# A change to a kernel

A Trainium2 kernel in raw Bass. Each change is traced through the code before it is run; then its result is given, and at the end why.

## The inputs

The reference program's inputs, by name, type and shape:

~~~text
x: float32 [384, 1024]
src: int32 [12288]
dst: int32 [12288]
edge_type_5: int32 [12288]
L0_gnn_edge_type_weights: float32 [4]
L0_gnn_wq: float32 [1024, 1024]
L0_gnn_bq: float32 [1024]
L0_gnn_wk: float32 [1024, 1024]
L0_gnn_bk: float32 [1024]
L0_gnn_wv: float32 [1024, 1024]
L0_gnn_bv: float32 [1024]
L0_gnn_wiq: float32 [1024, 1024]
L0_gnn_biq: float32 [1024]
L0_gnn_wik: float32 [1024, 1024]
L0_gnn_bik: float32 [1024]
L0_gnn_wiv: float32 [1024, 1024]
L0_gnn_biv: float32 [1024]
L0_gnn_wo: float32 [1024, 1024]
L0_gnn_bo: float32 [1024]
L0_mix_wq: float32 [1024, 1024]
L0_mix_wk: float32 [1024, 1024]
L0_mix_wv: float32 [1024, 1024]
L0_mix_wo: float32 [1024, 1024]
L0_mix_bo: float32 [1024]
L0_ffn_expert_sel: float32 [32, 1024]
L0_ffn_keys: float32 [32, 1024, 512]
L0_ffn_values: float32 [32, 512, 1024]
~~~

## The kernel

This version passes the check below. Parts that the changes do not touch are left out, as marked.

~~~python
from contextlib import ExitStack
import concourse.bass as bass
from concourse import mybir
F32 = mybir.dt.float32
FR = mybir.dt.float32r
BF16 = mybir.dt.bfloat16
F16 = mybir.dt.float16
I32 = mybir.dt.int32
U32 = mybir.dt.uint32
ACT = mybir.ActivationFunctionType
ALU = mybir.AluOpType
AX_X = mybir.AxisListType.X
P = 128
N = 384
NT = N // P
D = 1024
DC = D // P
H = 16
HD = D // H
E = 12288
EC = E // P
LAYERS = EC // 2
NE = 32
ES = 512
EF = ES // P
TOPK = 4
HALF = 512
SLOTS_MAX = (N * TOPK) // P + NE - 1
PAIRS_MIN, PAIRS_MAX = NE // 2, (SLOTS_MAX + 1) // 2
SLOTS = 2 * PAIRS_MAX + 1
FAR = 4096.0
NEG = -1.0e30
EPS_LN = 1e-5
EPS_MIX = 1e-6
RAW = 4
SUB = 4
RING = 5
XRAW = 8
XSUB = 8
XLEAD = 4
LEAD = 3
PROJ = [("mq", "F"), ("mk", "T"), ("mv", "T"), ("v", "F"), ("mo", "T"), ("q", "F"), ("v2", "T"),
        ("k", "F"), ("q2", "F"), ("k2", "F"), ("o", "T")]
CHUNKS = 4 * len(PROJ)
SUBS = 2 * CHUNKS
COLS = ["bq", "bk", "bv", "biq", "bik"]
CONSTS_AT = [("ident", P), ("after", P), ("ones", P), ("pair", P), ("iota", N), ("layer", EC), ("own", 2 * NT), ("first", NE)]
N_CONST = 6
N_ROWS = 3
# ... lines 50 to 55 left out
    jobs, bank, signalled, sub, at = {}, 0, 0, 0, 0
# ... lines 57 to 63 left out
        jobs[n] = dict(set=at % 2, first=bank, signals=signalled, banks=banks, sub=sub, sub_end=sub + subs, kind=kind.get(base), base=base,
                       half=int(n[-1]) if n[-1].isdigit() else 0)
# ... lines 66 to 75 left out
def gps_layer_kernel(nc, x, edges, etw, W, cols, rows, selT, keys, values, C, xt_dram, out):
    jobs, order = plan_jobs()
    assert jobs["o1"]["sub_end"] == SUBS
    ctx = ExitStack()
    with ctx:
        def sb(name, shape, dt):
            return ctx.enter_context(nc.sbuf_tensor(name, shape, dt))
        def sem(name):
            return ctx.enter_context(nc.semaphore(name))
        arena0 = (nc.sbuf_base + 31) // 32 * 32
        arena = sb("arena", [P, 3 * 6144 + 3 * 3072 + 32 + NT * N + D], F32)
        def at(name, shape, dt, off):
            return nc.alloc_sbuf_tensor_at(name, shape, dt, offset=arena0 + off)
        KB = 1024
        A0, A1, A2, F0, F1, F2 = 0, 24 * KB, 48 * KB, 72 * KB, 84 * KB, 96 * KB
        MASK = 108 * KB + 128
        BIV = MASK + NT * N * 4
        xnh, xnl = at("xnh", [P, DC, N], FR, A0), at("xnl", [P, DC, N], FR, A0 + 12 * KB)
        mah, mal = at("mah", [P, DC, N], FR, A1), at("mal", [P, DC, N], FR, A1 + 12 * KB)
        mbh, mbl = at("mbh", [P, DC, N], FR, A2), at("mbl", [P, DC, N], FR, A2 + 12 * KB)
        xn = at("xn", [P, NT, D], F32, F0)
# ... lines 97 to 113 left out
        wh_x = [at(f"wh_x{r}", [P, 2, HALF], FR, A0 + 8 * KB * r)[:, :, :] for r in range(3)]
        wl_x = [at(f"wl_x{r}", [P, 2, HALF], FR, A0 + 8 * KB * r + 4 * KB)[:, :, :] for r in range(3)]
# ... lines 116 to 121 left out
        xt = at("xt", [P, NT, D], F32, F0)
        xtT = at("xtT", [P, DC, N], F32, F1)
# ... lines 124 to 137 left out
        logit = at("logit", [NE, N], F32, route + 21 * KB)
# ... lines 139 to 145 left out
        wh = sb("wh", [P, SUB, 2, HALF], FR)
        wl = sb("wl", [P, SUB, 2, HALF], FR)
# ... lines 148 to 159 left out
        ident, after, ones = cst["ident"], cst["after"], cst["ones"]
        col = sb("col", [P, len(COLS), DC], F32)
        sel = sb("sel", [P, DC, NE], F32)
# ... lines 163 to 169 left out
        mv2 = sb("mv2", [P, NT, 4], F32)
# ... lines 171 to 175 left out
        ps = [ctx.enter_context(nc.psum_tensor(f"ps{b}", [P, 512], F32)) for b in range(8)]
# ... lines 177 to 181 left out
        s_lo = sem("s_lo")
        s_used = sem("s_used")
        s_bank = sem("s_bank")
        s_free = sem("s_free")
# ... lines 186 to 191 left out
        s_xn = sem("s_xn")
# ... lines 193 to 205 left out
        s_xt = sem("s_xt")
# ... lines 207 to 210 left out
        s_lg = sem("s_lg")
        s_lga = sem("s_lga")
# ... lines 213 to 230 left out
        att_units = H * NT
        att_free = jobs["att"]["first"]
        elu_banks = []
        def attention_act(act):
            units = H * NT
            for t in range(units + 7):
# ... lines 237 to 244 left out
                if 0 <= u < units:
# ... lines 246 to 249 left out
                    nc.scalar.activation(pT[:, h % 2, :, n * P:(n + 1) * P],
                                         ps[3 + u % 3][:, 0:N].rearrange("p (c n) -> p c n", n=P), ACT.Copy).then_inc(s_pt, 1)
                u = t - 6
                if u >= 0 and u % NT == NT - 1:
                    h = u // NT
                    r = slice(HD * (h % 2), HD * (h % 2) + HD)
                    act.wait_ge(s_pv, h + 1)
                    nc.scalar.activation(mbh[r, h // 2, :], ps[6 + h % 2][r, 0:N], ACT.Copy).then_inc(s_oh_hi, 1)
        def edge_mask(link, t, stage):
            code_t = mask[:, t, :]
# ... lines 260 to 302 left out
        def attention_pe(pe):
            units = H * NT
            pe.wait_ge(s_free, att_free)
            for t in range(units + 6):
# ... lines 307 to 321 left out
                u = t - 5
                if u >= 0 and u % NT == NT - 1:
                    h = u // NT
                    pe.wait_ge(s_pt, u + 1)
                    if h >= 2:
                        pe.wait_ge(s_o, h - 1)
                    for c in range(NT):
                        last = nc.tensor.matmul(ps[6 + h % 2][:, 0:N], v2[:, c, (h // 2) * P:(h // 2 + 1) * P], pT[:, h % 2, c, :],
                                                start=(c == 0), stop=(c == NT - 1))
                    last.then_inc(s_pv, 1)
        block = ctx.enter_context(nc.Block())
        def bank_filled(eng, j, b):
            if b == j["banks"] - 1 and j["sub_end"] > j["sub"]:
                eng.wait_ge(s_used, j["sub_end"])
            elif b == j["banks"] - 1 and j["base"] == "edge":
                eng.wait_ge(s_ohu, (j["half"] + 1) * LAYERS)
            else:
                eng.wait_ge(s_bank, j["signals"] + b + 1)
        def split_early(name):
            k = order.index(name)
            return k + 1 == len(order) or jobs[order[k + 1]]["kind"] is not None
        def load_done(c):
            return 16 * (c // RAW + 1)
        raw_of = [raw[:, r, :, :] for r in range(RAW)] + [t[:, :, :] for t in raw_x]
        wh_of = [wh[:, r, :, :] for r in range(SUB)] + wh_x
        wl_of = [wl[:, r, :, :] for r in range(SUB)] + wl_x
        def x_load_done(c, j):
            r = c % XRAW
            return 16 * ((CHUNKS // RAW if r < RAW else 0) + c // XRAW + 1) + 16 * j
        @block.sync
        def _(sp):
            for t in range(NT):
                sp.dma_start(acc[:, t, :], x[t * P:(t + 1) * P, :]).then_inc(s_x[t], 16)
            sp.wait_ge(s_const, 16 * N_CONST)
            for c in range(CHUNKS):
                if c >= RAW:
                    sp.wait_ge(s_lo, 2 * (c - RAW + 1))
                n = PROJ[c // 4][0]
                sp.dma_start(raw[:, c % RAW, :, :], W[n][c % 4]).then_inc(s_load[c % RAW], 16)
# ... lines 361 to 363 left out
            def expert_half(src_ap, e, half, c):
                sp.dma_start(raw_of[c % XRAW], src_ap[bass.ds(e, 1), half].rearrange("a p k n -> p (a k) n"))\
                    .then_inc(s_load[c % XRAW], 16)
            def expert_chunks(src_ap, e, c, j):
                for half in range(2):
                    sp.wait_ge(s_lo, SUBS + 2 * (c + half - XRAW + 1) + 16 * j)
                    expert_half(src_ap, e, half, c + half)
            ahead = [src_ap[e, half] for src_ap, e in ((keys, 0), (keys, 1), (values, 0), (keys, 2), (values, 1), (keys, 3))
                     for half in range(2)]
            for c, chunk in enumerate(ahead):
                if c < RAW:
                    sp.wait_ge(s_lo, 2 * (CHUNKS + c - RAW + 1))
                elif c == RAW:
                    sp.wait_ge(s_pv, H)
                elif c >= XRAW:
                    sp.wait_ge(s_lo, SUBS + 2 * (c - XRAW + 1))
                sp.dma_start(raw_of[c % XRAW], chunk).then_inc(s_load[c % XRAW], 16)
            sp.wait_ge(s_slots, 1)
# ... lines 382 to 393 left out
        def _(pool):
            pool.wait_ge(s_rows, 16 * N_ROWS)
            pool.wait_ge(s_xn, NT)
            for t in range(NT):
                nc.gpsimd.tensor_tensor(acc[:, t, :], acc[:, t, :], bo_b[:, :], ALU.add).then_inc(s_pch, 1)
# ... lines 399 to 401 left out
            def pool_wait(s, value):
                pool.wait_ge(s, value)
                pool.sem_inc(s_seen, 1)
            def gather(s, p, count):
                nc.gpsimd.tensor_copy(gcol[p][:, :], gidx[:, bass.ds(s, 1)]).then_inc(s_pch, 1)
                pool_wait(s_pch, count)
                nc.gpsimd.indirect_dma_start(xg[p][:, :], None, xt_dram, bass.IndirectOffsetOnAxis(gcol[p][:, :].bitcast(U32), 0),
                                             bounds_check=N - 1, oob_is_err=False).then_inc(s_g[p], 16)
            def pool_slot(j, p, count, ahead):
# ... lines 411 to 414 left out
                nc.gpsimd.tensor_copy(pcol[:, :], gidx[:, bass.ds(s, 1)]).then_inc(s_pch, 1)
                pool_wait(s_pch, count + (2 if ahead else 1))
                pool_wait(s_ye0, s + 3)
                pool_wait(s_ye1, s + 3)
# ... lines 419 to 441 left out
        def _(act):
# ... lines 443 to 445 left out
            act.dma_start(iotah[:, :], C["iotah"]).then_inc(s_const, 16)
            act.dma_start(sel[:, :, :], selT).then_inc(s_const, 16)
            act.dma_start(call[:, :], C["all"]).then_inc(s_const, 16)
            done = [0]
            chain = [0]
            def link(ins):
                chain[0] += 1
                ins.then_inc(s_ach, 1)
                act.wait_ge(s_ach, chain[0])
            def split(upto):
                for s in range(done[0], min(upto, SUBS)):
                    c = s // 2
                    act.wait_ge(s_load[c % RAW], load_done(c))
                    if s >= SUB:
                        act.wait_ge(s_used, s - SUB + 1)
                    nc.scalar.activation(wh[:, s % SUB], raw[:, c % RAW, 2 * (s % 2):2 * (s % 2) + 2, :], ACT.Copy)\
                        .then_inc(s_hi, 1)
                done[0] = max(done[0], min(upto, SUBS))
            def split_expert(k, j):
                c = k // 2
                act.wait_ge(s_load[c % XRAW], x_load_done(c, j))
                if k >= XSUB or k < SUB:
                    act.wait_ge(s_used, SUBS + k + 1 - (XSUB if k >= XSUB else SUB) + 16 * j)
                nc.scalar.activation(wh_of[k % XSUB], raw_of[c % XRAW][:, 2 * (k % 2):2 * (k % 2) + 2, :], ACT.Copy)\
                    .then_inc(s_hi, 1)
            def bank_of(j, b):
                return ps[4 * j["set"] + b]
            colno = {n: k for k, n in enumerate(COLS)}
            bias_of = {"v": "bv", "q": "bq", "k": "bk"}
            into = {"v": mah, "q": mbh, "k": mah}
            ahi = [0]
            split(2)
            for name in order:
                j = jobs[name]
                if name == "att":
                    attention_act(act)
                    continue
                if name == "dup0":
                    act.wait_ge(s_spl, 1)
                    link(nc.scalar.activation(w4[:, 2, :], w4[:, 1, :], ACT.Exp, scale=-1.0))
                    nc.scalar.activation(w4[:, 3, :], w4[:, 2, :], ACT.Ln, bias=1.0).then_inc(s_ra, 1)
                split(j["sub_end"] + LEAD)
                oh_ = int(name[-1]) if name[-1].isdigit() else 0
                for b in range(j["banks"]):
                    pb = bank_of(j, b)
                    if b == 1 and split_early(name):
                        split(j["sub_end"] + LEAD + 1)
                    base = j["base"]
                    if base in ("xT", "mT"):
                        bank_filled(act, j, b)
                        if name == "mT0" and b == 0:
                            act.wait_ge(s_bias, NT)
                        nc.scalar.activation((xnh if base == "xT" else mbh)[:, 4 * oh_ + b, :], pb[:, 0:N], ACT.Copy).then_inc(s_ahi, 1)
                    elif base in into:
                        bank_filled(act, j, b)
                        o = 4 * oh_ + b
                        nc.scalar.activation(into[base][:, o, :], pb[:, 0:N], ACT.Identity,
                                             bias=col[:, colno[bias_of[base]], o:o + 1]).then_inc(s_ahi, 1)
                    elif base in ("mq", "mk"):
                        width = N if base == "mq" else HALF
                        bank_filled(act, j, b)
                        if len(elu_banks) >= 2:
                            act.wait_ge(s_free, elu_banks[-2] + 1)
                        t = etmp[:, len(elu_banks) % 2, 0:width]
                        link(nc.scalar.activation(t, pb[:, 0:width], ACT.Relu, scale=-1.0))
                        nc.scalar.activation(t, t, ACT.Exp, scale=-1.0).then_inc(s_ahi, 1)
                        elu_banks.append(j["first"] + b)
            for k in range(4):
                split_expert(k, 0)
            act.wait_ge(s_free, jobs["o1"]["first"] + jobs["o1"]["banks"] + att_units)
            for t in range(NT):
                act.dma_start(out[t * P:(t + 1) * P, :], acc[:, t, :]).then_inc(s_out, 16)
            for t in range(NT):
                act.wait_ge(s_xt, t + 1)
                act.dma_start(xt_dram[t * P:(t + 1) * P, :], xt[:, t, :]).then_inc(s_xtd, 16)
            for b in range(1, DC, 2):
                act.wait_ge(s_t, H * NT + b + 1)
                nc.scalar.activation(xtT[:, b, :], ps[b][:, 0:N], ACT.Copy).then_inc(s_lga, 1)
            for k in range(4, 4 + XLEAD):
                split_expert(k, 0)
            act.wait_ge(s_r_t, 1)
            nc.scalar.activation(gates[:, :, :], ps[2][:, 0:NT * NE].rearrange("p (t e) -> p t e", e=NE), ACT.Exp,
                                 scale=-1.0).then_inc(s_ra, 1)
            def x_hi(count, p):
                act.wait_ge(s_xT, count)
                for b in range(2):
                    ins = nc.scalar.activation(xgTh[p][:, 4 * b:4 * b + 4, :], ps[2 + b][:, :].rearrange("p (c t) -> p c t", t=P), ACT.Copy)
                ins.then_inc(s_xhi, 1)
            def h_out(used, s):
                act.wait_ge(s_used, used)
                nc.scalar.activation(hsb[:, :], ps[0][:, :], ACT.Relu, scale=tabf[:, 1, bass.ds(s, 1)]).then_inc(s_h, 1)
            def h_hi(count, p):
                act.wait_ge(s_hT, count)
                nc.scalar.activation(hTh[p][:, :, :], ps[1][:, :].rearrange("p (c t) -> p c t", t=P), ACT.Copy).then_inc(s_hhi, 1)
            def y_second(j, p, used):
                act.wait_ge(s_used, used)
                act.wait_ge(s_scd, 2 * j + p + 1)
                nc.scalar.activation(ysb[p][:, HALF:D], ps[5 + 2 * p][:, :], ACT.Copy).then_inc(s_ye1, 1)
            def act_slot(j, p, ahead):
                k = 8 * p
                used = SUBS + 8 * p + 16 * j
                for q in range(8, 10):
                    split_expert(k + q, j)
# ... lines 549 to 563 left out
            x_hi(2, 1)
            h_out(SUBS + 4, 0)
            h_hi(1, 0)
            with act.Fori(0, last) as j:
                for p in range(2):
                    act_slot(j, p, True)
            act_slot(last, 0, False)
            y_second(last, 1, SUBS + 16 + 16 * last)
        @block.vector
        def _(dve):
            chain = [0]
            def link(ins):
                chain[0] += 1
                ins.then_inc(s_dch, 1)
                dve.wait_ge(s_dch, chain[0])
            done = [0]
            def split(upto):
                for s in range(done[0], min(upto, SUBS)):
                    dve.wait_ge(s_hi, s + 1)
                    nc.vector.tensor_tensor(wl[:, s % SUB], raw[:, (s // 2) % RAW, 2 * (s % 2):2 * (s % 2) + 2, :],
                                            wh[:, s % SUB].bitcast(F32), ALU.subtract).then_inc(s_lo, 1)
                done[0] = max(done[0], min(upto, SUBS))
            def row_stats(t, k):
                link(nc.vector.bn_stats(stats[:, t, k, :], acc[:, t, k * 512:(k + 1) * 512]))
            def norms(out_tile, done_sem):
                for t in range(NT):
                    link(nc.vector.bn_aggr(mv2[:, t, 0:2], stats[:, t, :, :].rearrange("p a b -> p (a b)")))
                v, y, z = mv2[:, :, 1], mv2[:, :, 2], mv2[:, :, 3]
                link(nc.vector.tensor_scalar(v, v, EPS_LN, None, ALU.add))
                link(nc.vector.tensor_single_scalar(z.bitcast(I32), v.bitcast(I32), 1, ALU.logical_shift_right))
                link(nc.vector.tensor_scalar(y.bitcast(I32), z.bitcast(I32), -1.0, float(0x5F3759DF), ALU.mult, ALU.add))
                for _ in range(3):
                    link(nc.vector.tensor_tensor(z, y, y, ALU.mult))
                    link(nc.vector.tensor_tensor(z, z, v, ALU.mult))
                    link(nc.vector.tensor_scalar(z, z, -0.5, 1.5, ALU.mult, ALU.add))
                    link(nc.vector.tensor_tensor(y, y, z, ALU.mult))
                for t in range(NT):
                    nc.vector.tensor_scalar(out_tile[:, t, :], acc[:, t, :], mv2[:, t, 0:1], mv2[:, t, 2:3],
                                            ALU.subtract, ALU.mult).then_inc(done_sem, 1)
            for t in range(NT):
                dve.wait_ge(s_x[t], 16)
                for k in range(2):
                    row_stats(t, k)
            norms(xn, s_xn)
            dve.wait_ge(s_const, 16 * N_CONST)
            link(nc.vector.tensor_copy(ef[:, 0:3, :], ei[:, :, :]))
            nc.vector.scalar_tensor_tensor(ef[:, 3, :], ef[:, 0, :], float(N), ef[:, 1, :], ALU.mult, ALU.add).then_inc(s_key, 1)
            dve.wait_ge(s_key, 1)
            link(nc.vector.tensor_scalar(ei[:, 2, :], ef[:, 2, :], 3.0, None, ALU.add))
            link(nc.vector.tensor_single_scalar(ei[:, 2, :], ei[:, 2, :], 3, ALU.bitwise_and))
            link(nc.vector.tensor_tensor(ei[:, 2, :], ei[:, 2, :], cst["layer"][:, :], ALU.add))
            link(nc.vector.tensor_single_scalar(code[:, :].bitcast(I32), ei[:, 2, :], 23, ALU.logical_shift_left))
            nc.vector.scalar_tensor_tensor(w4[:, 1, :], w4[:, 0, :], -1.0, w4[:, 0, :], ALU.mult, ALU.max).then_inc(s_spl, 1)
            link(nc.vector.memset(mv[:, :, :, P], 1.0))
            colno = {n: k for k, n in enumerate(COLS)}
            bias_of = {"v": "bv", "q": "bq", "k": "bk", "q2": "biq", "k2": "bik"}
            parts = {"v": (mah, mal), "q": (mbh, mbl), "k": (mah, mal)}
            ahi = 0
            elus = 0
            def split_expert(k, j):
                dve.wait_ge(s_hi, SUBS + k + 1 + 16 * j)
                nc.vector.tensor_tensor(wl_of[k % XSUB], raw_of[(k // 2) % XRAW][:, 2 * (k % 2):2 * (k % 2) + 2, :],
                                        wh_of[k % XSUB].bitcast(F32), ALU.subtract).then_inc(s_lo, 1)
            decode_at = ["mT1", "mo0", "mo1", "q0", "q1", "v20", "v21", "k0", "k1"]
            for name in order:
                j = jobs[name]
                if name == "att":
                    attention_dve(dve)
                    continue
                if name == "o1":
                    split(SUBS)
                    for k in range(3):
                        split_expert(k, 0)
                if not name.startswith("xT"):
                    split(j["sub_end"] + LEAD)
                half = int(name[-1]) if name[-1].isdigit() else 0
                base = j["base"]
                if name == "mq1":
                    dve.wait_ge(s_ra, 1)
                    link(nc.vector.scalar_tensor_tensor(w4[:, 4, :], w4[:, 0, :], 0.0, w4[:, 3, :], ALU.max, ALU.add))
                if name.startswith("edge"):
# ... lines 645 to 651 left out
                for b in range(j["banks"]):
                    if b == 1 and (name.startswith("xT") or split_early(name)):
                        split(half if name.startswith("xT") else j["sub_end"] + LEAD + 1)
                    pb = ps[4 * j["set"] + b]
                    if name != "lin":
                        bank_filled(dve, j, b)
                    if name.startswith("dup"):
# ... lines 659 to 664 left out
                        last.then_inc(s_free, 1)
                        dve.wait_ge(s_free, j["first"] + b + 1)
                        if name == "dup5" and b == 3:
                            link(nc.vector.scalar_tensor_tensor(ef[:, 2, :], dup[:, :], 0.5, code[:, :], ALU.is_lt, ALU.mult))
# ... lines 669 to 674 left out
                    elif base in parts:
# ... lines 676 to 679 left out
                        nc.vector.scalar_tensor_tensor(lo[:, o, :], pb[:, 0:N], col[:, colno[bias_of[base]], o:o + 1],
                                                       hi[:, o, :].bitcast(F32), ALU.add, ALU.subtract).then_inc(s_free, 1)
                    elif base in ("mq", "mk"):
                        width = N if base == "mq" else HALF
                        to = mq[:, 4 * half + b, :] if base == "mq" else mk[:, b, half * HALF:(half + 1) * HALF]
                        t = etmp[:, elus % 2, 0:width]
                        ahi += 1
                        dve.wait_ge(s_ahi, ahi)
                        elus += 1
                        nc.vector.scalar_tensor_tensor(to, pb[:, 0:width], 0.0, t, ALU.max, ALU.add).then_inc(s_free, 1)
                    elif base in ("q2", "k2"):
                        o = 4 * half + b
                        to = q2 if base == "q2" else k2
                        nc.vector.tensor_scalar(to[:, o, :], pb[:, 0:N], col[:, colno[bias_of[base]], o:o + 1],
                                                float(HD) ** -0.5 if base == "q2" else 1.0, ALU.add, ALU.mult).then_inc(s_free, 1)
                    elif base == "mv":
                        nc.vector.tensor_copy(mv[:, b, 4 * half:4 * half + 4, 0:P], pb[:, :].rearrange("p (c e) -> p c e", e=P)).then_inc(s_free, 1)
                    elif base == "v2":
                        if half == 0 and b == 0:
                            dve.wait_ge(s_rows, 16 * N_ROWS)
                        cs = slice(half * HALF, (half + 1) * HALF)
                        nc.vector.tensor_tensor(v2[:, b, cs], pb[:, :], biv_b[:, cs], ALU.add).then_inc(s_free, 1)
                    elif base in ("mo", "o"):
                        cs = slice(half * HALF, (half + 1) * HALF)
                        nc.vector.tensor_tensor(acc[:, b, cs], pb[:, :], acc[:, b, cs], ALU.add).then_inc(s_free, 1)
                    elif name.startswith("edge"):
                        if half == 0:
                            nc.vector.tensor_copy(mask[:, b, :], pb[:, 0:N]).then_inc(s_free, 1)
                        else:
                            nc.vector.tensor_copy(mtmp[:, :], pb[:, 0:N]).then_inc(s_free, 1)
                            dve.wait_ge(s_free, j["first"] + b + 1)
                            link(nc.vector.copy_predicated(mask[:, b, :], mtmp[:, :].bitcast(U32), mtmp[:, :]))
                    elif name == "lin":
                        if b == 0:
                            bank_filled(dve, j, 2)
                        n = min(3, DC - 3 * b)
                        view = pb[:, 0:n * (P + 1)].rearrange("p (c e) -> p c e", e=P + 1)
                        nc.vector.tensor_tensor(kvks[:, 3 * b:3 * b + n, 0:P], view[:, :, 0:P],
# ... lines 718 to 721 left out
                        last.then_inc(s_free, 1)
                    elif base == "mix":
                        n = min(3, DC - 3 * b)
                        view = pb[:, 0:n * (P + 2)].rearrange("p (c e) -> p c e", e=P + 2)
                        den, inv = qden[:, 0, 0:2 * n], qden[:, 1, 0:2 * n]
# ... lines 727 to 731 left out
                        last.then_inc(s_free, 1)
                        dve.wait_ge(s_free, j["first"] + b + 1)
                if name in decode_at:
                    edge_mask(link, decode_at.index(name) // 3, decode_at.index(name) % 3)
                if name == "o0":
                    for t in range(NT):
                        dve.wait_ge(s_free, j["first"] + t + 1 + att_units)
                        row_stats(t, 0)
                if name == "o1":
                    dve.wait_ge(s_free, j["first"] + j["banks"] + att_units)
            for t in range(NT):
                row_stats(t, 1)
            norms(xt, s_xt)
            for b in range(0, DC, 2):
                dve.wait_ge(s_t, H * NT + b + 1)
                nc.vector.tensor_copy(xtT[:, b, :], ps[b][:, 0:N]).then_inc(s_lg, 1)
            for k in range(3, 3 + XLEAD):
                split_expert(k, 0)
            rv = [0]
            def step(ins):
                rv[0] += 1
                ins.then_inc(s_rv, 1)
            def steps_done():
                dve.wait_ge(s_rv, rv[0])
            def rlink(ins):
                step(ins)
                steps_done()
            iota, own = cst["iota"], cst["own"]
            dve.wait_ge(s_r, 1)
            nc.vector.tensor_copy(logit[:, :], ps[0][0:NE, 0:N]).then_inc(s_lg, 1)
            rlink(nc.vector.memset(small[:, 2, :], 0.0))
            dve.wait_ge(s_ra, 2)
            rlink(nc.vector.tensor_scalar(gates[:, :, :], gates[:, :, :], 1.0, None, ALU.add))
            rlink(nc.vector.reciprocal(gates[:, :, :], gates[:, :, :]))
            for t in range(NT):
                step(nc.vector.max(m8[:, t, :], gates[:, t, :]))
            steps_done()
            for t in range(NT):
                step(nc.vector.max_index(i8[:, t, :], m8[:, t, :], gates[:, t, :]))
            steps_done()
            rlink(nc.vector.tensor_copy(i8f[:, :, :], i8[:, :, :]))
            for t in range(NT):
                step(nc.vector.tensor_tensor(oh[:, t * TOPK:(t + 1) * TOPK, :], iota[:, None, 0:NE].to_broadcast([P, TOPK, NE]),
                                             i8f[:, t, 0:TOPK, None].to_broadcast([P, TOPK, NE]), ALU.is_equal))
            steps_done()
            nc.vector.tensor_reduce(member[:, :, :], oh[:, :, :].rearrange("p (t k) e -> p t e k", k=TOPK), AX_X, ALU.add)\
                .then_inc(s_mem, 1)
            split_expert(3 + XLEAD, 0)
            dve.wait_ge(s_r, 2)
            ranks = ps[1][:, 0:NT * NE].rearrange("p (t e) -> p t e", e=NE)
            tot = ps[3][:, 0:NE]
            rlink(nc.vector.tensor_scalar(small[:, 1, :], tot, P + 0.5, None, ALU.is_gt))
            for t in range(2, NT):
                rlink(nc.vector.scalar_tensor_tensor(small[:, 1, :], tot, t * P + 0.5, small[:, 1, :], ALU.is_gt, ALU.add))
            rlink(nc.vector.tensor_tensor_scan(small[:, 3, :], small[:, 1, :], small[:, 2, :], 0.0, ALU.add, ALU.add))
            rlink(nc.vector.tensor_tensor(small[:, 4, :], small[:, 3, :], small[:, 1, :], ALU.subtract))
            rlink(nc.vector.tensor_scalar(small[:, 4, :], small[:, 4, :], float(P), float(P * (NE - 1)), ALU.mult, ALU.add))
            rlink(nc.vector.tensor_tensor(small[:, 5, :], small[:, 4, :], cst["first"][:, :], ALU.subtract))
            rlink(nc.vector.tensor_tensor(rank[:, :, :], ranks, cst["first"][:, None, :].to_broadcast([P, NT, NE]), ALU.add))
            rlink(nc.vector.scalar_tensor_tensor(further[:, :, :], ranks, P - 0.5, small[:, 5, None, :].to_broadcast([P, NT, NE]),
                                                 ALU.is_gt, ALU.mult))
# ... lines 793 to 833 left out
            def x_lo(count, p):
                dve.wait_ge(s_xhi, count)
                for b in range(2):
                    ins = nc.vector.tensor_tensor(xgTl[p][:, 4 * b:4 * b + 4, :], ps[2 + b][:, :].rearrange("p (c t) -> p c t", t=P),
                                                  xgTh[p][:, 4 * b:4 * b + 4, :].bitcast(F32), ALU.subtract)
                ins.then_inc(s_xlo, 1)
            def h_lo(count, p):
                dve.wait_ge(s_hhi, count)
                nc.vector.tensor_tensor(hTl[p][:, :, :], ps[1][:, :].rearrange("p (c t) -> p c t", t=P),
                                        hTh[p][:, :, :].bitcast(F32), ALU.subtract).then_inc(s_hlo, 1)
            def y_first(j, p, used):
                dve.wait_ge(s_used, used)
                dve.wait_ge(s_scd, 2 * j + p + 1)
                nc.vector.tensor_copy(ysb[p][:, 0:HALF], ps[4 + 2 * p][:, :]).then_inc(s_ye0, 1)
            def dve_slot(j, p, ahead):
                k = 8 * p
                for q in range(8, 11):
                    split_expert(k + q, j)
                if ahead:
                    x_lo(2 * j + p + 3, p)
                split_expert(k + 11, j)
                y_first(j, p, SUBS + 10 + 8 * p + 16 * j)
                h_lo(2 * j + p + 2, 1 - p)
                for q in range(12, 16):
                    split_expert(k + q, j)
# ... lines 859 to 870 left out
        def _(pe):
            def mm3(o, ah, al, bh_, bl_, start, stop):
                nc.tensor.matmul(o, ah, bh_, start=start, stop=False)
                nc.tensor.matmul(o, ah, bl_, start=False, stop=False)
                return nc.tensor.matmul(o, al, bh_, start=False, stop=stop)
# ... lines 876 to 880 left out
            for name in order:
# ... lines 882 to 891 left out
                if name == "o0":
                    pe.wait_ge(s_pt, att_units)
                    pe.wait_ge(s_o, H - 1)
                bk = [ps[4 * j["set"] + b] for b in range(4)]
                if name.startswith("dup"):
                    pe.wait_ge(s_key, 1)
                    for b in range(4):
                        for q in range(4):
                            g = 16 * half + 4 * b + q
                            last = nc.tensor.transpose(bk[b][:, q * P:(q + 1) * P], ef[:, 3, g:g + 1].to_broadcast([P, P]), ident[:, :])
                        last.then_inc(s_bank, 1)
                elif base in ("xT", "mT"):
                    if base == "mT":
                        pe.wait_ge(s_free, end["mix2"])
                    for t in range(NT):
                        if base == "xT":
                            pe.wait_ge(s_xn, t + 1)
                        for b in range(4):
                            o = 4 * half + b
                            last = nc.tensor.transpose(bk[b][:, t * P:(t + 1) * P], (xn if base == "xT" else mixed)[:, t, o * P:(o + 1) * P],
                                                       ident[:, :])
                            if t == NT - 1:
                                last.then_inc(s_bank, 1)
                elif name.startswith("edge"):
                    for c in range(LAYERS):
                        g = half * LAYERS + c
                        pe.wait_ge(s_oh, g + 1)
                        for t in range(NT):
                            last = nc.tensor.matmul(bk[t][:, 0:N], ohs[:, g % 4, t * P:(t + 1) * P], ohd[:, g % 4, :],
                                                    start=(c == 0), stop=(c == LAYERS - 1))
                            if c == LAYERS - 1 and t < NT - 1:
                                last.then_inc(s_bank, 1)
                        last.then_inc(s_ohu, 1)
                elif name == "lin":
                    pe.wait_ge(s_free, end["mv1"])
                    for c in range(DC):
                        for t in range(NT):
                            last = nc.tensor.matmul(bk[c // 3][:, (c % 3) * (P + 1):(c % 3 + 1) * (P + 1)], mk[:, t, c * P:(c + 1) * P],
                                                    mv[:, t, c, :], start=(t == 0), stop=(t == NT - 1))
                        if c % 3 == 2 or c == DC - 1:
                            last.then_inc(s_bank, 1)
                elif base == "mix":
                    if half == 0:
                        pe.wait_ge(s_free, end["lin"])
                    for c in range(DC):
                        last = nc.tensor.matmul(bk[c // 3][:, (c % 3) * (P + 2):(c % 3 + 1) * (P + 2)], mq[:, c, half * P:(half + 1) * P],
                                                kvks[:, c, :], start=True, stop=True)
                        if c % 3 == 2 or c == DC - 1:
                            last.then_inc(s_bank, 1)
                else:
                    xh, xl = src_of[base]
                    for q in range(4):
                        s = j["sub"] + q
                        if base in needs and half == 0:
                            made_by = jobs[needs[base] + str(q // 2)]
                            pe.wait_ge(s_free, made_by["first"] + 2 * (q % 2) + 2)
                        if name == "o0":
                            pe.wait_ge(s_o, 4 * (q + 1))
                        pe.wait_ge(s_lo, s + 1)
                        for kb in range(2):
                            i = 2 * q + kb
                            first, fin = q == 0 and kb == 0, q == 3 and kb == 1
                            for b in range(j["banks"]):
                                if first and bankwise and j["free"]:
                                    pe.wait_ge(s_free, j["bank_free"][b])
                                if j["kind"] == "F":
                                    bs = slice(b * P, (b + 1) * P)
                                    last = mm3(bk[b][:, 0:N], wh[:, s % SUB, kb, bs], wl[:, s % SUB, kb, bs],
                                               xh[:, i, :], xl[:, i, :], first, fin)
                                else:
                                    bs = slice(b * P, (b + 1) * P)
                                    last = mm3(bk[b][:, :], xh[:, i, bs], xl[:, i, bs],
                                               wh[:, s % SUB, kb, :], wl[:, s % SUB, kb, :], first, fin)
                                if fin and b < j["banks"] - 1:
                                    last.then_inc(s_bank, 1)
                        last.then_inc(s_used, 1)
            for t in range(NT):
                pe.wait_ge(s_xt, t + 1)
                for b in range(DC):
                    if t == 0 and b == 4:
                        pe.wait_ge(s_free, end["o1"] + att_units)
                    last = nc.tensor.transpose(ps[b][:, t * P:(t + 1) * P], xt[:, t, b * P:(b + 1) * P], ident[:, :])
                    if t == NT - 1:
                        last.then_inc(s_t, 1)
            for b in range(DC):
                pe.wait_ge((s_lg, s_lga)[b % 2], b // 2 + 1)
                last = nc.tensor.matmul(ps[0][0:NE, 0:N], sel[:, b, :], xtT[:, b, :], start=(b == 0), stop=(b == DC - 1))
            last.then_inc(s_r, 1)
            pe.wait_ge(s_lg, DC // 2 + 1)
            for t in range(NT):
                last = nc.tensor.transpose(ps[2][:, t * NE:(t + 1) * NE], logit[:, t * P:(t + 1) * P], ident[0:NE, 0:NE])
            last.then_inc(s_r_t, 1)
            pe.wait_ge(s_mem, 1)
            nc.tensor.matmul(ps[1][:, 0:NT * NE], after[:, :], member[:, :, :].rearrange("p t e -> p (t e)"), start=True, stop=False)
            for t in range(1, NT):
                nc.tensor.matmul(ps[1][:, t * NE:NT * NE], ones[:, :], member[:, t - 1, None, :].to_broadcast([P, NT - t, NE]),
                                 start=False, stop=(t == NT - 1))
            for t in range(NT):
                last = nc.tensor.matmul(ps[3][:, 0:NE], ones[:, :], member[:, t, :], start=(t == 0), stop=(t == NT - 1))
            last.then_inc(s_r, 1)
            for q in range(NT * TOPK):
                if q % TOPK == 0:
                    pe.wait_ge(s_1h, q // TOPK + 1)
                last = nc.tensor.matmul(ps[2][:, 0:2 * SLOTS], lane1h[:, q, :], slot1h[:, q, :, :].rearrange("p m s -> p (m s)"),
                                        start=(q == 0), stop=(q == NT * TOPK - 1))
            last.then_inc(s_r, 1)
            def half_chunk(k, j, lhs, q, o, first, fin):
                pe.wait_ge(s_lo, SUBS + k + 1 + 16 * j)
                for kb in range(2):
                    b = 2 * q + kb
                    last = mm3(o, lhs[0][:, b, :], lhs[1][:, b, :], wh_of[k % XSUB][:, kb, :], wl_of[k % XSUB][:, kb, :],
                               first and kb == 0, fin and kb == 1)
                last.then_inc(s_used, 1)
            def do_keys(k, j, p, count, quarters=range(4)):
                pe.wait_ge(s_xlo, count)
                for q in quarters:
                    half_chunk(k + q, j, (xgTh[p], xgTl[p]), q, ps[0][:, :], q == 0, q == 3)
            def do_values(k, j, p, v):
                if v == 0:
                    pe.wait_ge(s_hlo, 2 * j + p + 1)
                pe.wait_ge((s_ye0, s_ye1)[v], 2 * j + p + 1)
                for q in range(2):
                    half_chunk(k + q, j, (hTh[p], hTl[p]), q, ps[4 + 2 * p + v][:, :], q == 0, q == 1)
            def x_T(p, landed):
                pe.wait_ge(s_g[p], landed)
                for b in range(DC):
                    last = nc.tensor.transpose(ps[2 + b // 4][:, (b % 4) * P:(b % 4 + 1) * P], xg[p][:, b * P:(b + 1) * P], ident[:, :])
                last.then_inc(s_xT, 1)
            def h_T(count):
                pe.wait_ge(s_h, count)
                for b in range(EF):
                    last = nc.tensor.transpose(ps[1][:, b * P:(b + 1) * P], hsb[:, b * P:(b + 1) * P], ident[:, :])
                last.then_inc(s_hT, 1)
            def pe_slot(j, p, ahead):
                do_keys(4 + 8 * p, j, 1 - p, 2 * j + p + 2)
                if ahead:
                    x_T(p, 16 * j + 32)
                do_values(8 + 8 * p, j, p, 0)
                h_T(2 * j + p + 2)
                do_values(10 + 8 * p, j, p, 1)
# ... lines 1032 to 1044 left out
def kernel(**inputs):
# ... lines 1046 to 1051 left out
    def given(name, a):
        a = _np.ascontiguousarray(a)
        arrays["in_" + name] = a
        return nc.dram_tensor("in_" + name, a.shape, _mybir.dt.from_np(a.dtype), kind="ExternalInput").ap()
    a = {k: _np.asarray(v) for k, v in inputs.items()}
    def edge_layout(v):
        return v.reshape(EC, P).T
    def weight_layout(w):
        return w.T.reshape(2, 4, P, 2, HALF).transpose(3, 0, 2, 1, 4).reshape(4, P, 4, HALF)
# ... lines 1061 to 1063 left out
    W = {n: given("w_" + n, weight_layout(a[names[n]])) for n, _ in PROJ}
# ... lines 1065 to 1072 left out
    consts = {
        "ident": _np.eye(P), "after": p[None, :] > p[:, None], "ones": _np.ones((P, P)),
        "pair": (p[None, :] // HD) == (p[:, None] // HD), "iota": _np.tile(_np.arange(N), (P, 1)),
        "layer": _np.tile(4 * (_np.arange(EC) % LAYERS) + 32, (P, 1)), "own": _np.concatenate([tok, FAR - tok], axis=1),
        "first": _np.tile(P * _np.arange(NE), (P, 1)),
    }
    C = {"all": given("c_all", _np.concatenate([_np.asarray(consts[n]).astype(f4) for n, _ in CONSTS_AT], axis=1))}
    C["iotah"] = given("c_iotah", consts["iota"].astype(_np.float16))
    xt_dram = nc.dram_tensor("xt_dram", (N, D), F32).ap()
    out = nc.dram_tensor("out_dram", (N, D), F32, kind="ExternalOutput").ap()
# ... lines 1083 to 1088 left out
~~~

## The check

Each version is built for the chip and then run in the instruction-level simulator with its race detector on. The run must end, and the outputs must be finite and agree with the reference within bounds. A version can fail by a data race, a semaphore race, a deadlock, NaN or inf, wrong values, a read of memory that it has not written, or a refusal by the build. The simulator fills memory that was never written with NaN and refuses most reads of bytes that still belong to an earlier tile.

## Change 1, to the kernel above

~~~diff
--- before.py
+++ after.py
@@ -343,8 +343,8 @@
         def load_done(c):
             return 16 * (c // RAW + 1)
         raw_of = [raw[:, r, :, :] for r in range(RAW)] + [t[:, :, :] for t in raw_x]
-        wh_of = [wh[:, r, :, :] for r in range(SUB)] + wh_x
-        wl_of = [wl[:, r, :, :] for r in range(SUB)] + wl_x
+        wh_of = wh_x + [wh[:, r, :, :] for r in range(SUB)]
+        wl_of = wl_x + [wl[:, r, :, :] for r in range(SUB)]
         def x_load_done(c, j):
             r = c % XRAW
             return 16 * ((CHUNKS // RAW if r < RAW else 0) + c // XRAW + 1) + 16 * j
@@ -464,8 +464,8 @@
             def split_expert(k, j):
                 c = k // 2
                 act.wait_ge(s_load[c % XRAW], x_load_done(c, j))
-                if k >= XSUB or k < SUB:
-                    act.wait_ge(s_used, SUBS + k + 1 - (XSUB if k >= XSUB else SUB) + 16 * j)
+                if k >= SUB:
+                    act.wait_ge(s_used, SUBS + k + 1 - XSUB + 16 * j)
                 nc.scalar.activation(wh_of[k % XSUB], raw_of[c % XRAW][:, 2 * (k % 2):2 * (k % 2) + 2, :], ACT.Copy)\
                     .then_inc(s_hi, 1)
             def bank_of(j, b):
@@ -485,6 +485,9 @@
                     link(nc.scalar.activation(w4[:, 2, :], w4[:, 1, :], ACT.Exp, scale=-1.0))
                     nc.scalar.activation(w4[:, 3, :], w4[:, 2, :], ACT.Ln, bias=1.0).then_inc(s_ra, 1)
                 split(j["sub_end"] + LEAD)
+                if name == "o1":
+                    for k in range(4):
+                        split_expert(k, 0)
                 oh_ = int(name[-1]) if name[-1].isdigit() else 0
                 for b in range(j["banks"]):
                     pb = bank_of(j, b)
@@ -510,8 +513,6 @@
                         link(nc.scalar.activation(t, pb[:, 0:width], ACT.Relu, scale=-1.0))
                         nc.scalar.activation(t, t, ACT.Exp, scale=-1.0).then_inc(s_ahi, 1)
                         elu_banks.append(j["first"] + b)
-            for k in range(4):
-                split_expert(k, 0)
             act.wait_ge(s_free, jobs["o1"]["first"] + jobs["o1"]["banks"] + att_units)
             for t in range(NT):
                 act.dma_start(out[t * P:(t + 1) * P, :], acc[:, t, :]).then_inc(s_out, 16)
@@ -585,10 +586,10 @@
                 done[0] = max(done[0], min(upto, SUBS))
             def row_stats(t, k):
                 link(nc.vector.bn_stats(stats[:, t, k, :], acc[:, t, k * 512:(k + 1) * 512]))
-            def norms(out_tile, done_sem):
-                for t in range(NT):
+            def norms(t0, t1, out_tile, done_sem):
+                for t in range(t0, t1):
                     link(nc.vector.bn_aggr(mv2[:, t, 0:2], stats[:, t, :, :].rearrange("p a b -> p (a b)")))
-                v, y, z = mv2[:, :, 1], mv2[:, :, 2], mv2[:, :, 3]
+                v, y, z = mv2[:, t0:t1, 1], mv2[:, t0:t1, 2], mv2[:, t0:t1, 3]
                 link(nc.vector.tensor_scalar(v, v, EPS_LN, None, ALU.add))
                 link(nc.vector.tensor_single_scalar(z.bitcast(I32), v.bitcast(I32), 1, ALU.logical_shift_right))
                 link(nc.vector.tensor_scalar(y.bitcast(I32), z.bitcast(I32), -1.0, float(0x5F3759DF), ALU.mult, ALU.add))
@@ -597,14 +598,14 @@
                     link(nc.vector.tensor_tensor(z, z, v, ALU.mult))
                     link(nc.vector.tensor_scalar(z, z, -0.5, 1.5, ALU.mult, ALU.add))
                     link(nc.vector.tensor_tensor(y, y, z, ALU.mult))
-                for t in range(NT):
+                for t in range(t0, t1):
                     nc.vector.tensor_scalar(out_tile[:, t, :], acc[:, t, :], mv2[:, t, 0:1], mv2[:, t, 2:3],
                                             ALU.subtract, ALU.mult).then_inc(done_sem, 1)
             for t in range(NT):
                 dve.wait_ge(s_x[t], 16)
                 for k in range(2):
                     row_stats(t, k)
-            norms(xn, s_xn)
+            norms(0, NT, xn, s_xn)
             dve.wait_ge(s_const, 16 * N_CONST)
             link(nc.vector.tensor_copy(ef[:, 0:3, :], ei[:, :, :]))
             nc.vector.scalar_tensor_tensor(ef[:, 3, :], ef[:, 0, :], float(N), ef[:, 1, :], ALU.mult, ALU.add).then_inc(s_key, 1)
@@ -632,7 +633,7 @@
                     continue
                 if name == "o1":
                     split(SUBS)
-                    for k in range(3):
+                    for k in range(4):
                         split_expert(k, 0)
                 if not name.startswith("xT"):
                     split(j["sub_end"] + LEAD)
@@ -702,6 +703,10 @@
                     elif base in ("mo", "o"):
                         cs = slice(half * HALF, (half + 1) * HALF)
                         nc.vector.tensor_tensor(acc[:, b, cs], pb[:, :], acc[:, b, cs], ALU.add).then_inc(s_free, 1)
+                        if name == "o1":
+                            dve.wait_ge(s_free, j["first"] + b + 1 + att_units)
+                            row_stats(b, 1)
+                            norms(b, b + 1, xt, s_xt)
                     elif name.startswith("edge"):
                         if half == 0:
                             nc.vector.tensor_copy(mask[:, b, :], pb[:, 0:N]).then_inc(s_free, 1)
@@ -739,13 +744,10 @@
                         row_stats(t, 0)
                 if name == "o1":
                     dve.wait_ge(s_free, j["first"] + j["banks"] + att_units)
-            for t in range(NT):
-                row_stats(t, 1)
-            norms(xt, s_xt)
             for b in range(0, DC, 2):
                 dve.wait_ge(s_t, H * NT + b + 1)
                 nc.vector.tensor_copy(xtT[:, b, :], ps[b][:, 0:N]).then_inc(s_lg, 1)
-            for k in range(3, 3 + XLEAD):
+            for k in range(4, 7):
                 split_expert(k, 0)
             rv = [0]
             def step(ins):
@@ -776,7 +778,7 @@
             steps_done()
             nc.vector.tensor_reduce(member[:, :, :], oh[:, :, :].rearrange("p (t k) e -> p t e k", k=TOPK), AX_X, ALU.add)\
                 .then_inc(s_mem, 1)
-            split_expert(3 + XLEAD, 0)
+            split_expert(7, 0)
             dve.wait_ge(s_r, 2)
             ranks = ps[1][:, 0:NT * NE].rearrange("p (t e) -> p t e", e=NE)
             tot = ps[3][:, 0:NE]
@@ -938,6 +940,21 @@
                                                 kvks[:, c, :], start=True, stop=True)
                         if c % 3 == 2 or c == DC - 1:
                             last.then_inc(s_bank, 1)
+                elif name == "o1":
+                    for b in range(NT):
+                        bs = slice(b * P, (b + 1) * P)
+                        for q in range(4):
+                            s = j["sub"] + q
+                            if b == 0:
+                                pe.wait_ge(s_lo, s + 1)
+                            for kb in range(2):
+                                i = 2 * q + kb
+                                last = mm3(bk[b][:, :], mbh[:, i, bs], mbl[:, i, bs], wh[:, s % SUB, kb, :], wl[:, s % SUB, kb, :],
+                                           i == 0, i == DC - 1)
+                                if i == DC - 1 and b < NT - 1:
+                                    last.then_inc(s_bank, 1)
+                            if b == NT - 1:
+                                last.then_inc(s_used, 1)
                 else:
                     xh, xl = src_of[base]
                     for q in range(4):
~~~

### Trace

1. Hunks in order.
   - `wh_of`/`wl_of`: expert sub-chunks 0-3 (mod 8) use the arena tiles `wh_x`/`wl_x`, and 4-7 use `wh`/`wl`.
   - ACT `split_expert`: no `s_used` wait for k < 4; for k >= 4 the target is SUBS+k-7+16j.
   - ACT: `split_expert(0..3)` moves from after the job loop to the start of job o1.
   - DVE `norms` takes a row-tile range; the `xn` call covers 0..NT.
   - DVE at o1: four expert splits instead of three.
   - DVE in o1's bank loop: wait `s_free`, `row_stats(b, 1)`, `norms(b, b+1, xt, s_xt)`; the tail block is removed.
   - DVE later splits become 4..6, then 7.
   - PE: own o1 branch, bank outermost, `s_used` only in bank 2.

2. ACT's waits for k = 4..7. SUBS = 88, and `wh_of[4]` is `wh[:, 0]`, last holding sub 84. The target is 88+5-8 = 85, which counts subs 0..84. k = 7 waits for 88 and overwrites sub 87's slot. For k = 8 the target is 89, the use of expert sub 0, as before. The steady loop's printed calls all use k >= 8, so its formula is unchanged.

3. Does `s_used` 85 really free slot 0 under the new PE order? In o1, q = 0 is read by banks 0, 1 and 2, and the increment sits under `if b == NT - 1`, on the second kb matmul of that q. Matmuls complete in program order by the Trainium skill's tensor engine page, so 85 comes after all three reads. The count is 84 before o1 and 88 after.

4. Can bank-outer order starve its operands? Bank 0 needs all four subs 84..87 before any o1 increment. ACT's split of s = 87 waits for `s_used` 84, which o0 supplies. DVE's split follows `s_hi` 88 and gives `s_lo` 88. SUB = 4 slots hold exactly these four subs. No cycle.

5. Expert loads at o1. SP's c = 0 waits for `s_lo` 2*(44-4+1) = 82, c = 1 for 84; both are o0 subs. ACT waits for 16*(11+0+1) = 192 on load semaphores 0 and 1. DVE's `split_expert(3, 0)` waits for `s_hi` 92, given by ACT before its o1 bank loop. ACT needs nothing that DVE produces later. The moved splits do not deadlock.

6. Are k = 0..3 safe without an `s_used` wait? `wh_x0..2` fill A0 to A0+24 KB, exactly over `xnh`/`xnl`. ACT has just run `split(SUBS)`, whose s = 87 required `s_used` 84. That completes o0, hence on PE all earlier projections and attention. o1 reads `mbh`/`mbl` in A2, a separate range. The first three tiles close.

7. The fourth `wh_x` is in left-out lines. If it lay in A2, ACT would overwrite o1's operand. `route` reaches past route+21 KB with a 1.5 KB `logit`, so at least 22.5 KB. `raw_x` (4 x 8 KB) may be loaded from `s_pv` = H, while o0 reads A2, so it cannot use A2; `xt` and `xtT` hold F0 and F1. If those tiles are all in the arena, that packing leaves A2 for `route`, and F2 or the mask/biv range for the fourth tile. This is an inference, not a printed line; an A2 placement looks unlikely.

8. PE o1 arithmetic. Each bank sees i = 0..7 with `mm3` start only at i = 0 and stop at i = 7. The first matmul clears its own bank's bits; banks are separate. Per bank the order of sums is the former one. `s_bank` rises for banks 0 and 1, and bank 2 is announced by `s_used` 88, as `bank_filled` expects.

9. The new branch has no `bank_free` wait; are the banks free? Before o0, PE waits for `s_pt` att_units and `s_o` 15, and in o0's q = 3 for `s_o` 16. The printed ACT reads of banks 3-5 end with `s_pt`, and the reads of banks 6 and 7 feed the `s_o` chain. Score-bank reads should precede the transposed probabilities, though attention_dve is left out. o0 uses the other set. Attention's waits on the same queue appear to cover o1's banks, and also the last `mbh`/`mbl` parts.

10. DVE in o1. After bank b's add, DVE waits for `s_free` first+b+1+att_units, so `bn_stats` reads landed `acc`. Half 0's statistics were linked in o0. `norms(b, b+1, ...)` uses [P,1] columns of `mv2`, each step linked; columns of other row tiles are untouched. The increments of `s_xt` remain 1, 2, 3. `xt` lies in F0, away from o1's operands. The Vector operands are legal fp32 or int32 in SBUF, with one PSUM input in the add.

11. The early `s_xt` changes what PE knows. Formerly `s_xt` 1 implied all of o1 was evacuated; now it implies bank 0 only. PE then writes `ps[0]`..`ps[3]` at t = 0 before `if t == 0 and b == 4: pe.wait_ge(s_free, end["o1"] + att_units)`. If o1 were in set 0, the write of `ps[1]` would race with DVE's read. The set is `at % 2`, and plan_jobs is partly left out.

12. Counting jobs before att: 20 projection halves, xT 2, mT 2, dup 6, edge 2, lin 1, mix 3, which is 36. If att does not advance `at`, o0 has set 0 and o1 has banks 4..6. If it does, o1 has banks 0..2. The wait placed exactly at b == 4 fits o1 in the upper set; the `s_o` H-1 wait before o0 hints the other way, since `ps[6]` is read for head 14. The b == 4 guard is the more specific statement, but parity stays unproved.

13. With o1 in 4..6, `s_xt` 1 follows all of o0's evacuation, so banks 0..3 are free, and b = 4 waits for the end of o1. DVE reaches that count without needing the transposes, so no cycle.

14. Remaining places. ACT's output DMA waits for the full o1 `s_free` count. PE's `half_chunk` indexes the same permuted lists, so names agree. DVE runs 0-3, then 4-6, then 7, keeping `s_lo` order; ACT gives `s_hi` in order 0-7.

15. Every visible count and slot closes. The riskiest access is the PE transpose into banks 1..3 after the earlier `s_xt`, closed if o1 holds the upper set; a data race there is the main alternative, followed by the fourth arena tile's placement. The forecast is a pass.

Verdict before the run: it passes the check (chance of passing: 70 in 100).

### Result

The version failed with a data race.

~~~text
PsumBankConflict: PSUM bank conflict (core 0): PE WRITE(ps1) and the earlier DVE READ(ps1) both use PSUM bank 1, partitions 0-31, and nothing orders them: the earlier instruction is DVE instruction #880 and engine PE is only synchronized with DVE instructions through #879.
Prior Instruction I-3346 : DVE TensorTensor wait:S[s_bank]>=112 out=[dt.float32@acc_set+1536:[[3072, 128], [1, 512]]] in=[dt.float32@ps1_set:[[512, 128], [1, 512]], dt.float32@acc_set+1536:[[3072, 128], [1, 512]]] op=AluOpType.add  update:S[s_free]++1
Current Instruction I-6779 :  PE Matmult out=[dt.float32@ps1_set:[[512, 128], [1, 128]]] in=[dt.float32@c_all_set:[[1030, 128], [1, 128]], dt.float32@xt_96_set+128:[[3072, 128], [1, 128]]] start_tensor_calc=True stop_tensor_calc=True is_transpose=True tile_size=(128, 128) tile_position=(0, 0) 
~~~

## Trying a fix

Step 11 found it: o1 is in set 0, contrary to step 15. I-6779, PE's transpose into `ps1`, knows DVE only through #879; #880 is the o1 add reading `ps1`. Banks 1 and 2 each need their own `s_free` count, which keeps the early start.

~~~diff
--- before.py
+++ after.py
@@ -986,4 +986,6 @@
                 pe.wait_ge(s_xt, t + 1)
                 for b in range(DC):
+                    if t == 0 and 0 < b < NT:
+                        pe.wait_ge(s_free, jobs["o1"]["first"] + b + 1 + att_units)
                     if t == 0 and b == 4:
                         pe.wait_ge(s_free, end["o1"] + att_units)
~~~

The new waits use the count DVE itself waits for after each o1 add, so banks 1 and 2 are read out before the transposes write them. Bank 0 is covered by `s_xt` 1. DVE reaches both counts without any transpose, so no cycle arises. No space or semaphore total changes. What remains is a second fault behind the first, such as the placement of the fourth `wh_x` tile, which is not printed; a pass is likely. Chance of passing: 86 in 100.

The patched version passed the check.

The pass confirms that ordering the t = 0 writes of `ps[1]` and `ps[2]` after o1's adds cures the fault; it was not run on a chip. "Banks 1 and 2 each need their own `s_free` count" is false: one wait for o1's last add before b = 1 would also do. "Keeps the early start" holds for banks 0 and 1 only. From b = 2, PE waits for o1's last add, giving up that overlap.

## Why change 1 failed

A PSUM bank may be overwritten by another engine, in a quadrant that was read, only after the last read of that quadrant is known to be done; this comes from the code and the message. Before the change, `s_xt` rose only after all three o1 adds.

A chip would be harmed too when the accesses overlap: the Trainium skill's PSUM page has a TensorE write against a VectorE read of one bank and quadrant raise `PSUM_COLLISION` and corrupt the read.

The trace in hindsight. Step 11 described the fault exactly, then step 12 weighed it down by calling the b == 4 guard "the more specific statement" for o1 in the upper set. Step 11 had already said that `s_xt` 1 formerly implied all of o1 was evacuated. That made the guard redundant in the old code whichever set o1 had, so it was no evidence of placement.

The printed wait `pe.wait_ge(s_o, H - 1)` before o0 was the better sign: 15 releases `ps[6]` after head 14 but not `ps[7]`. That fits o0 in banks 4..6, hence o1 in 0..2 by `at % 2`.

Step 13 argues from a placement that does not hold, and so does the closure that step 15 makes conditional on the upper set. Step 7 placed the fourth tile by inference; the patched version keeps the same lists, and the check raised nothing there.

To carry over. When a completion signal is raised per tile instead of once after all tiles, list every buffer that the consumer overwrites after its first wait and find the wait that frees each one. A later guard that the old signal made redundant proves nothing about which banks are in use.
